# A change to a kernel

A Trainium2 kernel in raw Bass. Each change is traced through the code before it is run; then its result is given, and at the end why.

## The inputs

From the reference program:

~~~python
kernel_name = 'mk_adj_preln_d1_adj_r2_d31cf9'
_drawn_inputs = setup_inputs
def setup_inputs(seed: int=0):
    np.random.seed(seed)
    _w = jnp.asarray
    def _rec_inputs():
        import jax
        import jax.numpy as jnp
        _gk = jax.random.key(seed)
        x = 7.22e-05 + 1 * jax.random.normal(jax.random.fold_in(_gk, 1), (32, 256, 512), jnp.float32)
        _w = (1.0 + jnp.arange(256, dtype=jnp.float32)) ** (-0.5)
        _w = _w / _w.mean()
        _pij = jnp.clip(0.03125 * _w[:, None] * _w[None, :], 0.0, 1.0)
        _a = jax.random.uniform(jax.random.fold_in(_gk, 2), (32, 256, 256)) < _pij
        _a = jnp.logical_or(_a, jnp.swapaxes(_a, -1, -2))
        _a = jnp.logical_or(_a, jnp.eye(256, dtype=bool))
        _af = _a.astype(jnp.float32)
        _af = _af * jax.random.uniform(jax.random.fold_in(_gk, 3), (32, 256, 256), jnp.float32, 0.05, 4.42607)
        adj = _af
        return (x, adj)
    x, adj = _rec_inputs()
    def _L0_gnn_setup():
        import jax, jax.numpy as jnp
        import numpy as np
        NUM_HEADS = 16
        key = jax.random.key(seed)
        ks = jax.random.split(key, 7)
        B, N, D = (16, 256, 512)
        return {'x': jax.random.normal(ks[0], (B, N, D), dtype=jnp.float32), 'spatial_encoding': jax.random.normal(ks[1], (B, N, N), dtype=jnp.float32), 'edge_encoding': jax.random.normal(ks[2], (B, N, N), dtype=jnp.float32), 'Wq': jax.random.normal(ks[3], (D, D), dtype=jnp.float32) * D ** (-0.5), 'Wk': jax.random.normal(ks[4], (D, D), dtype=jnp.float32) * D ** (-0.5), 'Wv': jax.random.normal(ks[5], (D, D), dtype=jnp.float32) * D ** (-0.5), 'Wo': jax.random.normal(ks[6], (D, D), dtype=jnp.float32) * D ** (-0.5)}
    _L0_gnn_all = _L0_gnn_setup()
    _L0_gnn_in = {k: v for k, v in _L0_gnn_all.items() if k in ('Wq', 'Wk', 'Wv', 'Wo')}
    del _L0_gnn_all
    return {'x': x, 'adj': adj, 'L0_gnn_Wq': _L0_gnn_in['Wq'], 'L0_gnn_Wk': _L0_gnn_in['Wk'], 'L0_gnn_Wv': _L0_gnn_in['Wv'], 'L0_gnn_Wo': _L0_gnn_in['Wo']}
def setup_inputs(seed=0):
    import zlib
    import numpy as np
    out = dict(_drawn_inputs(seed))
    spreads = {}
    factors = {'L0_gnn_Wq': 2.92, 'L0_gnn_Wk': 2.868}
    for name, (base, spread) in spreads.items():
        noise = np.random.default_rng([zlib.crc32(name.encode()), seed]).standard_normal(out[name].shape)
        drawn = base * np.exp(spread * noise) if base else spread * noise
        out[name] = jnp.asarray(drawn.astype(out[name].dtype))
    for name, factor in factors.items():
        out[name] = (out[name] * factor).astype(out[name].dtype)
    return out
~~~

## The kernel

This version passes the check below. Parts that the changes do not touch are left out, as marked.

~~~python
from contextlib import ExitStack
import concourse.bass as bass
from concourse import mybir
ALU = mybir.AluOpType
ACT = mybir.ActivationFunctionType
AX_X = mybir.AxisListType.X
F32 = mybir.dt.float32
F32R = mybir.dt.float32r
F16 = mybir.dt.float16
I32 = mybir.dt.int32
P = 128
HEADS = 16
EPS = 1e-5
GREATEST = 3.4e38
EXPONENT = 0x7F800000
LEAST_SCALE = 2.0 ** -100
W_TOP, H_TOP = 2.0 ** 14, 2.0 ** 9
PRODUCTS = {"qk": 24, "v": 12, "y": 12, "h": 4, "o": 4}
JOBS = {
    0: [("qk", 3, 0, 0, 12)],
    1: [("qk", 3, 0, 12, 24), ("v", 2, 0, 0, 2)],
    2: [("v", 2, 0, 2, 12), ("v", 3, 0, 0, 3)],
    3: [("v", 3, 0, 3, 12), ("o", 1, -1, 0, 4)],
    4: [("h", 0, 1, 0, 4), ("y", 0, -1, 0, 6)],
    5: [("y", 0, -1, 6, 9), ("h", 1, 1, 0, 4), ("y", 0, -1, 9, 12)],
    6: [("qk", 0, 1, 0, 12)],
    7: [("qk", 0, 1, 12, 24)],
    8: [("qk", 1, 1, 0, 12)],
    9: [("qk", 1, 1, 12, 24)],
    10: [("qk", 2, 1, 0, 12)],
    11: [("qk", 2, 1, 12, 24)],
    12: [("y", 1, -1, 0, 6)],
    13: [("y", 1, -1, 6, 12), ("o", 0, 0, 0, 4)],
    14: [("v", 0, 1, 0, 12)],
    15: [("v", 1, 1, 0, 12)],
}
ORDER = [j[:2] for hh in range(HEADS) for j in JOBS[hh] if j[3] == 0]
BANK = {job: i % 2 for i, job in enumerate(ORDER)}
LAST_JOBS = {15: [("y", 0, 0, 0, 6), ("y", 1, 0, 0, 6)]}
PER_BATCH = {"h": 2, "qk": 4, "v": 4, "o": 2, "y": 2}
AHEAD = 3
SCORE_BANK = [hh % 3 for hh in range(HEADS - 1)] + [1]
def bank_before(hh):
    return next(n for n in range(1, HEADS) if SCORE_BANK[hh - n] == SCORE_BANK[hh])
def jobs_at(hh, first, last):
    here = [j for j in JOBS[hh] if not (first and j[2] < 0) and not (last and j[2] > 0)]
    return here + (LAST_JOBS.get(hh, []) if last else [])
def ended_before(hh, first, last):
    if hh:
        return [j[:3] for j in jobs_at(hh - 1, first, last)
                if j[4] == PRODUCTS[j[0]]]
    return [(kind, n, d - 1) for kind, n, d, _, end in JOBS[HEADS - 1]
            if end == PRODUCTS[kind] and not (first and d < 1)]
def attention_block(nc, x, adj, wq, wk, wv, wo_t, out):
    B, N, D = x.shape
    NT = N // P
    KT = D // P
    HD = D // HEADS
    G = P // HD
    HALF = D // 2
    HH = HEADS // 2
    VW = 2 * HD + 2
    ONES, LOW = HD, HD + 1
    FREE = 3 * HD
    PAIRS = HEADS // 2
    UNTOP = 1.0 / (W_TOP * H_TOP)
    HALF_SCALE = 0.5 * float(D) ** -0.5
    STACKED = 16 * 3
    assert NT == 2 and KT == 4 and G == 4 and HD == 32
    x_d = x.rearrange("b (t p) d -> b p t d", p=P)
    adj_d = adj.rearrange("b (t p) m -> b p t m", p=P)
    out_d = out.rearrange("b (t p) d -> b p t d", p=P)
    with ExitStack() as ctx:
        def sb(name, shape, dt=F32):
            return ctx.enter_context(nc.sbuf_tensor(name, shape, dt))
        def psum(name):
            return ctx.enter_context(nc.psum_tensor(name, [P, 512], F32))
        def sem(name):
            return ctx.enter_context(nc.semaphore(name))
        WQ, WK, WV = range(3)
# ... lines 81 to 84 left out
        TURNS = [(WQ, 0), (WK, 0), (WV, 0), (WV, 1), (WQ, 1), (WK, 1)]
        x_in = sb("x_in", [P, NT, D])
        x_res = sb("x_res", [P, NT, D])
# ... lines 88 to 94 left out
        adj_in = sb("adj_in", [P, NT, N])
        adj_now = sb("adj_now", [P, NT, N])
        minus = [sb(f"minus{i}", [P, 2, NT, N]) for i in range(2)]
        BOUND = N // 4
        bounds = sb("bounds", [P, 4, 2 * NT, BOUND + 1])
        fold1 = [sb(f"fold1_{i}", [P, 2 * NT, N // 2]) for i in range(2)]
        some = [sb(f"some{i}", [P, 2 * NT]) for i in range(2)]
        factor = [sb(f"factor{i}", [P, 2 * NT]) for i in range(2)]
        o_raw = [sb(f"o_raw{i}", [P, 2 * NT, VW - 1]) for i in range(2)]
        probs = [sb(f"probs{i}", [P, NT, N]) for i in range(2)]
        pT_hi = [sb(f"pT_hi{i}", [P, NT, N], F16) for i in range(4)]
        pT_lo = [sb(f"pT_lo{i}", [P, NT, N], F16) for i in range(4)]
        o = sb("o", [P, NT, D])
        oT_hi = sb("oT_hi", [P, KT, N], F32R)
        oT_lo = sb("oT_lo", [P, KT, N], F32R)
        w_scale = sb("w_scale", [P, 3, 3, KT])
        EXTENT, SCALE, UNSCALE = range(3)
# ... lines 112 to 117 left out
        minus_half = sb("minus_half", [P, NT])
        rstd = sb("rstd", [P, NT])
        ident = sb("ident", [P, P])
        s_ps = [psum(f"s_ps{i}") for i in range(3)]
        pT_ps = [psum(f"pT_ps{i}") for i in range(2)]
        o_ps = psum("o_ps")
        o_sums = o_ps[:, :].rearrange("p (q c) -> p q c", c=P)
        job_ps = [psum(f"job_ps{i}") for i in range(2)] + [s_ps[0]]
        turn_ps = [pT_ps, s_ps[0:2], [s_ps[2], o_ps]]
        w_loaded = [[sem(f"w_loaded{i}_{half}") for half in range(2)] for i in range(3)]
        wo_loaded = [sem(f"wo_loaded{half}") for half in range(2)]
        w_extent, w_scales = sem("w_extent"), sem("w_scales")
        w_scaled, w_turned = sem("w_scaled"), sem("w_turned")
        w_high, w_split = sem("w_high"), sem("w_split")
# ... lines 132 to 134 left out
        x_loaded, adj_loaded, res_loaded = sem("x_loaded"), sem("adj_loaded"), sem("res_loaded")
        adj_copied = sem("adj_copied")
# ... lines 137 to 142 left out
        o_scaled = sem("o_scaled")
        stacked = [sem(f"stacked{j}") for j in range(G)]
        scores_ready, shifted, exp_done = sem("scores_ready"), sem("shifted"), sem("exp_done")
        pT_ready, pT_high, pT_split = sem("pT_ready"), sem("pT_high"), sem("pT_split")
        pv_done, folded1 = sem("pv_done"), sem("folded1")
        folded2 = sem("folded2")
        some_ready, rcp_ready = sem("some_ready"), sem("rcp_ready")
# ... lines 150 to 155 left out
        def settled(engine, name):
            engine.sem_inc(went_on[name], 1)
        def weight_waits(engine, i, half):
            engine.wait_ge(w_split, TURNS.index((i, half)) + 1)
        def bank(kind, n, b):
            if isinstance(b, int) and (kind, n, b) == ("h", 1, 0):
                return 1 - BANK[kind, n]
            if isinstance(b, int) and (kind, n, b) == ("o", 1, B - 1):
                return 2
            return BANK[kind, n]
        def count(kind, n, b):
            return b * PER_BATCH[kind] + (n + 1)
        def head_no(b, hh):
            return b * HEADS + hh
        def stack_count(half, b):
            return b * (2 * STACKED) + STACKED * (half + 1)
        @block.sync
        def _(sp):
            def stack(half, b, first):
                sp.wait_ge(taken["qk"], count("qk", 2 * half + 1, b))
                settled(sp, "sp")
                if not first:
                    sp.wait_ge(scores_ready, head_no(b, 0) + (HH * (half + 1) - HEADS))
                    settled(sp, "sp")
                for j in range(G):
                    for r, pair in enumerate((slice(1, 3), slice(0, 3, 2), slice(1, 4, 2))):
                        sp.dma_start(qk_stack[HD * r:HD * (r + 1), half, j, :, :, :].bitcast(F32),
                                     qk_parts[HD * j:HD * (j + 1), half, pair, :, :].bitcast(F32)
                                     ).then_inc(stacked[j], 16)
            def load_tokens(b):
                sp.wait_ge(h_ready, b)
                settled(sp, "sp")
                sp.dma_start(x_in[:, :, :], x_d[b]).then_inc(x_loaded, 16)
# ... lines 189 to 194 left out
            for half in range(2):
                sp.dma_start(wo_in[half][:, :, :],
                             wo_t.rearrange("(k p) n -> p k n", p=P)[:, 2 * half:2 * half + 2, :]
                             ).then_inc(wo_loaded[half], 16)
            sp.dma_start(x_res[:, :, :], x_d[0]).then_inc(res_loaded, 16)
            load_tokens(1)
            stack(0, 0, True)
            def body(b, first, last):
                if not last:
                    sp.wait_ge(adj_copied, b + 1)
                    settled(sp, "sp")
                    sp.dma_start(adj_in[:, :, :], adj_d[b + 1]).then_inc(adj_loaded, 16)
                stack(1, b, first)
                if not (last or isinstance(b, int) and b + 2 == B):
                    load_tokens(b + 2)
                if not first:
                    store(b - 1, 0)
                if not last:
                    stack(0, b + 1, False)
                if not first:
                    store(b - 1, 1)
                    sp.dma_start(x_res[:, :, :], x_d[b]).then_inc(res_loaded, 16)
            def store(b, t):
                sp.wait_ge(y_ready, b * NT + (t + 1))
                settled(sp, "sp")
                sp.dma_start(out_d[b, :, t, :], y[:, t, :]).then_inc(stored[t], 16)
            body(0, True, False)
            with sp.Fori(1, B - 2) as b:
# ... lines 223 to 230 left out
        def _(pe):
# ... lines 232 to 288 left out
            def scores(b, hh, early=False):
                if hh % HH < G:
                    pe.wait_ge(stacked[hh % G], stack_count(hh // HH, b))
                if not early:
                    pe.wait_ge(shifted, head_no(b, hh) + (1 - bank_before(hh)))
                stack = qk_stack[:, hh // HH, hh % G, :, hh % HH // G, :]
                for t in range(NT):
                    end = nc.tensor.matmul(s_ps[SCORE_BANK[hh]][:, t * N:(t + 1) * N], stack[:, 0, t * P:(t + 1) * P],
                                           stack[:, 1, :], start=True, stop=True)
                end.then_inc(scores_ready, 1)
            def transpose_probs(b, hh, early):
                pe.wait_ge(exp_done, head_no(b, hh) + 1)
                if not early:
                    pe.wait_ge(pT_split, head_no(b, hh) - 1)
                for m in range(NT):
                    for t in range(NT):
                        end = nc.tensor.transpose(pT_ps[hh % 2][:, m * N + t * P:m * N + (t + 1) * P],
                                                  probs[hh % 2][:, t, m * P:(m + 1) * P], ident[:, :])
                end.then_inc(pT_ready, 1)
            def values(b, hh, early):
                if hh % HH == 0:
                    pe.wait_ge(taken["v"], count("v", 2 * (hh // HH) + 1, b))
                if hh % 2 == 0 and not early:
                    pe.wait_ge(factor_ready, b * PAIRS + hh // 2)
                pe.wait_ge(pT_split, head_no(b, hh) + 1)
                for t in range(NT):
                    q = (hh % 2) * NT + t
                    ps = o_ps[:, q * P:(q + 1) * P]
                    for m in range(NT):
                        hi = pT_hi[hh % 4][:, m, t * P:(t + 1) * P]
                        lo = pT_lo[hh % 4][:, m, t * P:(t + 1) * P]
                        v = v_parts[:, m, hh, :]
                        nc.tensor.matmul(ps[:, 0:LOW + HD], hi, v[:, 0:LOW + HD], start=m == 0, stop=False)
                        end = nc.tensor.matmul(ps[:, 0:HD + 1], lo, v[:, 0:HD + 1], start=False, stop=m == NT - 1)
                end.then_inc(pv_done, 1)
            def turn(i, half):
                at = TURNS.index((i, half))
                pe.wait_ge(w_scaled, at + 1)
                if at >= 3:
                    pe.wait_ge(w_split, at - 2)
                for k in range(KT):
                    for t in range(2):
                        col = (k % 2) * HALF + t * P
                        end = nc.tensor.transpose(turn_ps[at % 3][k // 2][:, col:col + P],
                                                  w_in[i][:, 2 * half + t, k * P:(k + 1) * P], ident[:, :])
                end.then_inc(w_turned, 1)
            pe.wait_ge(constants, 3)
            for n in range(2):
                job("h", n, 0, 0, 4, 0)
# ... lines 338 to 347 left out
            turn(WK, 1)
            weight_waits(pe, WV, 0)
            job("v", 0, 0, 0, 12, 0)
            weight_waits(pe, WK, 1)
            for hh in range(AHEAD):
                scores(0, hh, True)
            job("qk", 2, 0, 0, 24, 0)
            job("v", 1, 0, 0, 12, 0)
            def body(b, first, last):
                for hh in range(HEADS):
                    transpose_probs(b, hh, first and hh < 2)
                    if hh + AHEAD < HEADS:
                        scores(b, hh + AHEAD)
                    elif not last:
                        scores(b + 1, hh + AHEAD - HEADS)
                    for was in range(hh - 2, hh) if hh % 2 == 0 else ():
                        if was >= 0:
                            values(b, was, first and was < 2)
                        elif not first:
# ... lines 367 to 371 left out
            body(0, True, False)
            pe.wait_ge(wo_split, 2)
            with pe.Fori(1, B - 1) as b:
                body(b, False, False)
            body(B - 1, False, True)
            for hh in range(HEADS - 2, HEADS):
                values(B - 1, hh, False)
            job("o", 1, -1, 0, 4, B)
            for n in range(NT):
                job("y", n, -1, 6, 12, B)
        @block.scalar
        def _(act):
# ... lines 384 to 389 left out
            def high_weight(i, half):
                at = TURNS.index((i, half))
                act.wait_ge(w_turned, at + 1)
                for j in range(2):
                    end = nc.scalar.activation(w_hi[i][:, 2 * j:2 * j + 2, half * HALF:(half + 1) * HALF],
                                               turn_ps[at % 3][j][:, :].rearrange("p (k n) -> p k n", k=2), ACT.Copy)
                end.then_inc(w_high, 1)
            def high_out_weight(half):
                act.wait_ge(o_scaled, half + 1)
                nc.scalar.activation(wo_hi[:, 2 * half:2 * half + 2, :], wo_in[half][:, :, :],
                                     ACT.Copy).then_inc(wo_high, 1)
# ... lines 401 to 425 left out
            def copy_outputs(b, pair, early):
                act.wait_ge(pv_done, head_no(b, 2 * pair + 2))
                if not early:
                    act.wait_ge(o_ready, b * PAIRS + (pair - 1))
                nc.scalar.activation(o_raw[pair % 2][:, :, :],
                                     o_ps[:, :].rearrange("p (q c) -> p q c", c=P)[:, :, 0:LOW + HD],
                                     ACT.Copy).then_inc(o_copied, 1)
            def exponentials(b, hh, early):
                act.wait_ge(shifted, head_no(b, hh) + 1)
                if not early:
                    act.wait_ge(pT_ready, head_no(b, hh) - 1)
                for t in range(NT):
                    end = nc.scalar.activation(probs[hh % 2][:, t, :], minus[hh // 2 % 2][:, hh % 2, t, :], ACT.Exp,
                                               bias=bounds[:, hh // 2 % 4, 2 * (hh % 2) + t, BOUND:BOUND + 1],
                                               scale=-1.0)
                end.then_inc(exp_done, 1)
            def high_probs(b, hh, early):
                act.wait_ge(pT_ready, head_no(b, hh) + 1)
                if not early:
                    act.wait_ge(pv_done, head_no(b, hh) - 3)
                nc.scalar.activation(pT_hi[hh % 4][:, :, :], pT_ps[hh % 2][:, :].rearrange("p (m n) -> p m n", m=NT),
                                     ACT.Copy).then_inc(pT_high, 1)
            def copy_adj(b):
                act.wait_ge(adj_loaded, (b + 1) * 16)
                if not (isinstance(b, int) and b == 0):
                    act.wait_ge(shifted, head_no(b, 0))
                nc.scalar.activation(adj_now[:, :, :], adj_in[:, :, :], ACT.Copy).then_inc(adj_copied, 1)
            scale_weight(WQ, 0)
# ... lines 454 to 476 left out
            def body(b, first, last):
                for hh in range(HEADS):
                    if hh % 2:
                        if hh > 1:
                            copy_outputs(b, hh // 2 - 1, first and hh < 7)
                        elif not first:
                            copy_outputs(b - 1, PAIRS - 1, False)
                    if hh + 1 < HEADS:
                        exponentials(b, hh + 1, first and hh + 1 < 2)
                    elif not last:
                        exponentials(b + 1, 0, False)
                    for kind, n, d in ended_before(hh, first, last):
                        take(kind, n, b + d, first and (kind, d) in (("v", 0), ("qk", 0)))
                    if hh == HEADS - 3 and not last:
                        copy_adj(b + 1)
                    high_probs(b, hh, first and hh < 4)
            body(0, True, False)
            with act.Fori(1, B - 1) as b:
                body(b, False, False)
            body(B - 1, False, True)
            copy_outputs(B - 1, PAIRS - 1, False)
            take("o", 1, B - 1)
            for n in range(NT):
                take("y", n, B - 1)
        @block.vector
        def _(dve):
            def moments_of(b):
                dve.wait_ge(x_loaded, (b + 1) * 16)
                for t in range(NT):
                    end = nc.vector.bn_stats(stats[:, t, :], x_in[:, t, :])
                end.then_inc(stats_done, 1)
                dve.wait_ge(stats_done, b + 1)
                settled(dve, "dve")
                for t in range(NT):
                    end = nc.vector.bn_aggr(mean_var[:, t, :], stats[:, t, :])
                end.then_inc(moments, 1)
            def weight_scales(i, half):
                part = slice(2 * half, 2 * half + 2)
                at = 3 * TURNS.index((i, half))
                dve.wait_ge(w_loaded[i][half], 16)
                nc.vector.tensor_reduce(w_scale[:, i, EXTENT, part], w_in[i][:, part, :], AX_X, ALU.max,
                                        apply_absolute_value=True).then_inc(w_extent, 1)
                dve.wait_ge(w_extent, at + 1)
                nc.vector.tensor_scalar(w_scale[:, i, EXTENT, part], w_scale[:, i, EXTENT, part], LEAST_SCALE,
                                        1.0 / W_TOP, ALU.max, ALU.mult).then_inc(w_extent, 1)
                dve.wait_ge(w_extent, at + 2)
                nc.vector.tensor_scalar(w_scale[:, i, SCALE, part].bitcast(I32),
                                        w_scale[:, i, EXTENT, part].bitcast(I32),
                                        EXPONENT, None, ALU.bitwise_and).then_inc(w_extent, 1)
                dve.wait_ge(w_extent, at + 3)
                nc.vector.reciprocal(w_scale[:, i, UNSCALE, part], w_scale[:, i, SCALE, part]).then_inc(w_scales, 1)
# ... lines 528 to 533 left out
            def low_weight(i, half):
                at = TURNS.index((i, half))
                dve.wait_ge(w_high, at + 1)
                for j in range(2):
                    cols = slice(half * HALF, (half + 1) * HALF)
                    end = nc.vector.tensor_tensor(
                        w_lo[i][:, 2 * j:2 * j + 2, cols],
                        turn_ps[at % 3][j][:, :].rearrange("p (k n) -> p k n", k=2),
                        w_hi[i][:, 2 * j:2 * j + 2, cols], ALU.subtract)
                end.then_inc(w_split, 1)
            def take(kind, n, b):
                if kind == "y":
                    return
# ... lines 547 to 569 left out
            def shift(b, hh, early):
                pair = hh // 2
                if hh % 2 == 0 and not early:
                    dve.wait_ge(folded1, b * PAIRS + (pair - 1))
                    dve.wait_ge(exp_done, head_no(b, hh) - 2)
                if hh == 0:
                    dve.wait_ge(adj_copied, b + 1)
                dve.wait_ge(scores_ready, head_no(b, hh) + 1)
                settled(dve, "dve")
                for t in range(NT):
                    end = nc.vector.tensor_tensor_reduce(
                        out=minus[pair % 2][:, hh % 2, t, :], in0=s_ps[SCORE_BANK[hh]][:, t * N:(t + 1) * N],
                        in1=adj_now[:, t, :], scale=-2.0, scalar=GREATEST, op0=ALU.add, op1=ALU.min,
                        accum_out=bounds[:, pair % 4, 2 * (hh % 2) + t, BOUND:BOUND + 1])
                end.then_inc(shifted, 1)
            def low_probs(b, hh, early):
                dve.wait_ge(pT_high, head_no(b, hh) + 1)
                nc.vector.tensor_tensor(pT_lo[hh % 4][:, :, :], pT_ps[hh % 2][:, :].rearrange("p (m n) -> p m n", m=NT),
                                        pT_hi[hh % 4][:, :, :], ALU.subtract).then_inc(pT_split, 1)
            def any_nonzero(b, pair):
                dve.wait_ge(folded2, b * PAIRS + (pair + 1))
                nc.vector.tensor_reduce(some[pair % 2][:, :], bounds[:, pair % 4, :, :], AX_X, ALU.max,
                                        apply_absolute_value=True).then_inc(some_ready, 1)
                dve.wait_ge(o_copied, b * PAIRS + (pair + 1))
                nc.vector.reciprocal(o_sums[:, :, FREE], o_sums[:, :, ONES]).then_inc(rcp_ready, 1)
            def factors(b, pair, early):
                dve.wait_ge(some_ready, b * PAIRS + (pair + 1))
                dve.wait_ge(rcp_ready, b * PAIRS + (pair + 1))
                if not early:
                    dve.wait_ge(o_ready, b * PAIRS + (pair - 1))
                nc.vector.scalar_tensor_tensor(factor[pair % 2][:, :], some[pair % 2][:, :], 0.0,
                                               o_sums[:, :, FREE], ALU.not_equal, ALU.mult).then_inc(factor_ready, 1)
# ... lines 602 to 611 left out
            weight_scales(WV, 1)
            for n in range(2):
                take("qk", n, 0)
            low_weight(WV, 0)
            low_weight(WV, 1)
            weight_scales(WQ, 1)
            weight_scales(WK, 1)
# ... lines 619 to 623 left out
            take("qk", 2, 0)
            for hh in range(2):
                shift(0, hh, True)
            def body(b, first, last):
                for hh in range(HEADS):
                    if hh + 2 < HEADS:
                        shift(b, hh + 2, first and hh + 2 < 4)
                    elif not last:
                        shift(b + 1, hh + 2 - HEADS, False)
                    pair = None
                    if hh % 2 and not (first and hh == 1):
                        pair = (b, hh // 2 - 1) if hh > 1 else (b - 1, PAIRS - 1)
                        any_nonzero(*pair)
                    for kind, n, d in ended_before(hh, first, last):
                        take(kind, n, b + d)
                    if pair:
                        factors(*pair, first and hh < 6)
                    low_probs(b, hh, first and hh < 2)
                    if not last and hh == 0:
                        moments_of(b + 1)
            body(0, True, False)
            with dve.Fori(1, B - 1) as b:
                body(b, False, False)
            body(B - 1, False, True)
            any_nonzero(B - 1, PAIRS - 1)
            factors(B - 1, PAIRS - 1, False)
            take("o", 1, B - 1)
        @block.gpsimd
        def _(pool):
# ... lines 653 to 676 left out
            def divide(b, pair):
                pool.wait_ge(factor_ready, b * PAIRS + (pair + 1))
                nc.gpsimd.tensor_tensor(o_raw[pair % 2][:, :, 0:HD], o_raw[pair % 2][:, :, 0:HD],
                                        o_raw[pair % 2][:, :, LOW:LOW + HD], ALU.add).then_inc(o_added, 1)
                pool.wait_ge(o_added, b * PAIRS + (pair + 1))
                col = 2 * pair * HD
                nc.gpsimd.tensor_tensor(
                    o[:, :, col:col + 2 * HD].rearrange("p t (h d) -> p h t d", h=2),
                    o_raw[pair % 2][:, :, 0:HD].rearrange("p (h t) d -> p h t d", h=2),
                    factor[pair % 2][:, :].rearrange("p (h t) -> p h t", h=2).unsqueeze(3).to_broadcast([P, 2, NT, HD]),
                    ALU.mult).then_inc(o_ready, 1)
            def residual(b, t):
                if t == 0:
                    pool.wait_ge(res_loaded, (b + 1) * 16)
                pool.wait_ge(taken["y"], count("y", t, b))
                nc.gpsimd.tensor_tensor(y[:, t, :], y[:, t, :], x_res[:, t, :], ALU.add).then_inc(y_ready, 1)
            def fold(b, pair, early):
                src = minus[pair % 2][:, :, :, :].rearrange("p h t n -> p (h t) n")
                f1, f2 = fold1[pair % 2], bounds[:, pair % 4, :, 0:BOUND]
                pool.wait_ge(shifted, head_no(b, 2 * pair + 2))
                nc.gpsimd.tensor_tensor(f1[:, :, :], src[:, :, 0:N // 2], src[:, :, N // 2:N],
                                        ALU.add).then_inc(folded1, 1)
                pool.wait_ge(folded1, b * PAIRS + (pair + 1))
                if not early:
                    pool.wait_ge(some_ready, b * PAIRS + (pair - 1))
                nc.gpsimd.tensor_tensor(f2, f1[:, :, 0:N // 4], f1[:, :, N // 4:N // 2],
                                        ALU.add).then_inc(folded2, 1)
            def low_out_weight(half):
                pool.wait_ge(wo_high, half + 1)
                nc.gpsimd.tensor_tensor(wo_lo[:, 2 * half:2 * half + 2, :], wo_in[half][:, :, :],
                                        wo_hi[:, 2 * half:2 * half + 2, :].bitcast(F32),
                                        ALU.subtract).then_inc(wo_split, 1)
# ... lines 709 to 717 left out
            for half in range(2):
                low_out_weight(half)
            pool.wait_ge(wo_split, 2)
            fold(0, 0, True)
            def body(b, first, last):
                for hh in range(HEADS):
                    if hh % 2 == 1:
                        if hh + 2 < HEADS:
                            fold(b, hh // 2 + 1, first and hh // 2 + 1 < 2)
                        elif not last:
                            fold(b + 1, 0, False)
                        if hh > 1:
                            divide(b, hh // 2 - 1)
                        elif not first:
                            divide(b - 1, PAIRS - 1)
                    if not last and hh == 1:
                        normalise(b + 1, False)
                    for kind, n, d in ended_before(hh, first, last):
                        if kind == "y":
                            residual(b + d, n)
            body(0, True, False)
            with pool.Fori(1, B - 1) as b:
                body(b, False, False)
            body(B - 1, False, True)
            divide(B - 1, PAIRS - 1)
            for t in range(NT):
                residual(B - 1, t)
_OUT = (32, 256, 512)
def kernel(x, adj, L0_gnn_Wq, L0_gnn_Wk, L0_gnn_Wv, L0_gnn_Wo):
# ... lines 747 to 759 left out
    args = [nc.dram_tensor(name, a.shape, mybir.dt.from_np(a.dtype), kind="ExternalInput").ap()
            for name, a in laid_out.items()]
    out = nc.dram_tensor("out", _OUT, mybir.dt.float32, kind="ExternalOutput").ap()
# ... lines 763 to 766 left out
~~~

## The check

Each version is built for the chip and then run in the instruction-level simulator with its race detector on. The run must end, and the outputs must be finite and agree with the reference within bounds. A version can fail by a data race, a semaphore race, a deadlock, NaN or inf, wrong values, a read of memory that it has not written, or a refusal by the build. The simulator fills memory that was never written with NaN and refuses most reads of bytes that still belong to an earlier tile.

## Change 1, to the kernel above

~~~diff
--- before.py
+++ after.py
@@ -17,40 +17,40 @@
 W_TOP, H_TOP = 2.0 ** 14, 2.0 ** 9
 PRODUCTS = {"qk": 24, "v": 12, "y": 12, "h": 4, "o": 4}
 JOBS = {
-    0: [("qk", 3, 0, 0, 12)],
-    1: [("qk", 3, 0, 12, 24), ("v", 2, 0, 0, 2)],
+    0: [("qk", 3, 0, 0, 13)],
+    1: [("qk", 3, 0, 13, 24), ("v", 2, 0, 0, 2)],
     2: [("v", 2, 0, 2, 12), ("v", 3, 0, 0, 3)],
-    3: [("v", 3, 0, 3, 12), ("o", 1, -1, 0, 4)],
-    4: [("h", 0, 1, 0, 4), ("y", 0, -1, 0, 6)],
-    5: [("y", 0, -1, 6, 9), ("h", 1, 1, 0, 4), ("y", 0, -1, 9, 12)],
-    6: [("qk", 0, 1, 0, 12)],
-    7: [("qk", 0, 1, 12, 24)],
-    8: [("qk", 1, 1, 0, 12)],
-    9: [("qk", 1, 1, 12, 24)],
-    10: [("qk", 2, 1, 0, 12)],
-    11: [("qk", 2, 1, 12, 24)],
-    12: [("y", 1, -1, 0, 6)],
-    13: [("y", 1, -1, 6, 12), ("o", 0, 0, 0, 4)],
-    14: [("v", 0, 1, 0, 12)],
-    15: [("v", 1, 1, 0, 12)],
+    3: [("v", 3, 0, 3, 12), ("y", 0, -1, 0, 2)],
+    4: [("h", 0, 1, 0, 4), ("y", 0, -1, 2, 6)],
+    5: [("h", 1, 1, 0, 4), ("qk", 0, 1, 0, 6)],
+    6: [("qk", 0, 1, 6, 16), ("o", 1, -1, 0, 4)],
+    7: [("qk", 0, 1, 16, 24), ("qk", 1, 1, 0, 6)],
+    8: [("qk", 1, 1, 6, 18)],
+    9: [("qk", 1, 1, 18, 24), ("qk", 2, 1, 0, 8)],
+    10: [("qk", 2, 1, 8, 22)],
+    11: [("qk", 2, 1, 22, 24), ("y", 0, -1, 6, 11)],
+    12: [("y", 0, -1, 11, 12), ("y", 1, -1, 0, 5)],
+    13: [("y", 1, -1, 5, 12)],
+    14: [("o", 0, 0, 0, 4), ("v", 0, 1, 0, 10)],
+    15: [("v", 0, 1, 10, 12), ("v", 1, 1, 0, 12)],
 }
-ORDER = [j[:2] for hh in range(HEADS) for j in JOBS[hh] if j[3] == 0]
-BANK = {job: i % 2 for i, job in enumerate(ORDER)}
+BANK = {("qk", 3): 0, ("v", 2): 1, ("v", 3): 2, ("y", 0): 0, ("h", 0): 1, ("h", 1): 2, ("qk", 0): 1, ("o", 1): 2,
+        ("qk", 1): 2, ("qk", 2): 1, ("y", 1): 2, ("o", 0): 0, ("v", 0): 1, ("v", 1): 2}
 LAST_JOBS = {15: [("y", 0, 0, 0, 6), ("y", 1, 0, 0, 6)]}
+TAKEN_AT_ONCE = [("h", 0), ("h", 1)]
 PER_BATCH = {"h": 2, "qk": 4, "v": 4, "o": 2, "y": 2}
 AHEAD = 3
-SCORE_BANK = [hh % 3 for hh in range(HEADS - 1)] + [1]
-def bank_before(hh):
-    return next(n for n in range(1, HEADS) if SCORE_BANK[hh - n] == SCORE_BANK[hh])
 def jobs_at(hh, first, last):
     here = [j for j in JOBS[hh] if not (first and j[2] < 0) and not (last and j[2] > 0)]
     return here + (LAST_JOBS.get(hh, []) if last else [])
 def ended_before(hh, first, last):
     if hh:
         return [j[:3] for j in jobs_at(hh - 1, first, last)
-                if j[4] == PRODUCTS[j[0]]]
+                if j[4] == PRODUCTS[j[0]] and j[:2] not in TAKEN_AT_ONCE]
     return [(kind, n, d - 1) for kind, n, d, _, end in JOBS[HEADS - 1]
             if end == PRODUCTS[kind] and not (first and d < 1)]
+def ended_in(hh, first, last):
+    return [j[:3] for j in jobs_at(hh, first, last) if j[:2] in TAKEN_AT_ONCE]
 def attention_block(nc, x, adj, wq, wk, wv, wo_t, out):
     B, N, D = x.shape
     NT = N // P
@@ -101,9 +101,8 @@
         some = [sb(f"some{i}", [P, 2 * NT]) for i in range(2)]
         factor = [sb(f"factor{i}", [P, 2 * NT]) for i in range(2)]
         o_raw = [sb(f"o_raw{i}", [P, 2 * NT, VW - 1]) for i in range(2)]
-        probs = [sb(f"probs{i}", [P, NT, N]) for i in range(2)]
-        pT_hi = [sb(f"pT_hi{i}", [P, NT, N], F16) for i in range(4)]
-        pT_lo = [sb(f"pT_lo{i}", [P, NT, N], F16) for i in range(4)]
+        p_parts = [sb(f"p_parts{i}", [P, 2, NT, N], F16) for i in range(4)]
+        pT = [sb(f"pT{i}", [P, 2 * NT * NT, P], F16) for i in range(4)]
         o = sb("o", [P, NT, D])
         oT_hi = sb("oT_hi", [P, KT, N], F32R)
         oT_lo = sb("oT_lo", [P, KT, N], F32R)
@@ -118,12 +117,12 @@
         minus_half = sb("minus_half", [P, NT])
         rstd = sb("rstd", [P, NT])
         ident = sb("ident", [P, P])
-        s_ps = [psum(f"s_ps{i}") for i in range(3)]
-        pT_ps = [psum(f"pT_ps{i}") for i in range(2)]
+        s_ps = [psum(f"s_ps{i}") for i in range(2)]
+        probs = [psum(f"probs{i}") for i in range(2)]
         o_ps = psum("o_ps")
         o_sums = o_ps[:, :].rearrange("p (q c) -> p q c", c=P)
-        job_ps = [psum(f"job_ps{i}") for i in range(2)] + [s_ps[0]]
-        turn_ps = [pT_ps, s_ps[0:2], [s_ps[2], o_ps]]
+        job_ps = [psum(f"job_ps{i}") for i in range(3)]
+        turn_ps = [probs, s_ps]
         w_loaded = [[sem(f"w_loaded{i}_{half}") for half in range(2)] for i in range(3)]
         wo_loaded = [sem(f"wo_loaded{half}") for half in range(2)]
         w_extent, w_scales = sem("w_extent"), sem("w_scales")
@@ -143,7 +142,7 @@
         o_scaled = sem("o_scaled")
         stacked = [sem(f"stacked{j}") for j in range(G)]
         scores_ready, shifted, exp_done = sem("scores_ready"), sem("shifted"), sem("exp_done")
-        pT_ready, pT_high, pT_split = sem("pT_ready"), sem("pT_high"), sem("pT_split")
+        p_high, p_split, p_turned = sem("p_high"), sem("p_split"), sem("p_turned")
         pv_done, folded1 = sem("pv_done"), sem("folded1")
         folded2 = sem("folded2")
         some_ready, rcp_ready = sem("some_ready"), sem("rcp_ready")
@@ -158,10 +157,8 @@
         def weight_waits(engine, i, half):
             engine.wait_ge(w_split, TURNS.index((i, half)) + 1)
         def bank(kind, n, b):
-            if isinstance(b, int) and (kind, n, b) == ("h", 1, 0):
-                return 1 - BANK[kind, n]
             if isinstance(b, int) and (kind, n, b) == ("o", 1, B - 1):
-                return 2
+                return 1
             return BANK[kind, n]
         def count(kind, n, b):
             return b * PER_BATCH[kind] + (n + 1)
@@ -199,21 +196,32 @@
             sp.dma_start(x_res[:, :, :], x_d[0]).then_inc(res_loaded, 16)
             load_tokens(1)
             stack(0, 0, True)
+            def turn_probs(b, hh, early):
+                sp.wait_ge(p_split, head_no(b, hh) + 1)
+                if not early:
+                    sp.wait_ge(pv_done, head_no(b, hh) - 3)
+                settled(sp, "sp")
+                sp.dma_start_transpose(pT[hh % 4][:, :, :],
+                                       p_parts[hh % 4][:, :, :, :].rearrange("p a t n -> p (a t n)")
+                                       ).then_inc(p_turned, 16)
             def body(b, first, last):
-                if not last:
-                    sp.wait_ge(adj_copied, b + 1)
-                    settled(sp, "sp")
-                    sp.dma_start(adj_in[:, :, :], adj_d[b + 1]).then_inc(adj_loaded, 16)
-                stack(1, b, first)
-                if not (last or isinstance(b, int) and b + 2 == B):
-                    load_tokens(b + 2)
-                if not first:
-                    store(b - 1, 0)
-                if not last:
-                    stack(0, b + 1, False)
-                if not first:
-                    store(b - 1, 1)
-                    sp.dma_start(x_res[:, :, :], x_d[b]).then_inc(res_loaded, 16)
+                for hh in range(HEADS):
+                    turn_probs(b, hh, first and hh < 4)
+                    if hh == 0 and not last:
+                        sp.wait_ge(adj_copied, b + 1)
+                        settled(sp, "sp")
+                        sp.dma_start(adj_in[:, :, :], adj_d[b + 1]).then_inc(adj_loaded, 16)
+                        if not (isinstance(b, int) and b + 2 == B):
+                            load_tokens(b + 2)
+                    if hh == 1:
+                        stack(1, b, first)
+                    if hh == 9 and not last:
+                        stack(0, b + 1, False)
+                    if hh == 14 and not first:
+                        store(b - 1, 0)
+                    if hh == 15 and not first:
+                        store(b - 1, 1)
+                        sp.dma_start(x_res[:, :, :], x_d[b]).then_inc(res_loaded, 16)
             def store(b, t):
                 sp.wait_ge(y_ready, b * NT + (t + 1))
                 settled(sp, "sp")
@@ -290,33 +298,23 @@
                 if hh % HH < G:
                     pe.wait_ge(stacked[hh % G], stack_count(hh // HH, b))
                 if not early:
-                    pe.wait_ge(shifted, head_no(b, hh) + (1 - bank_before(hh)))
+                    pe.wait_ge(shifted, head_no(b, hh) - 1)
                 stack = qk_stack[:, hh // HH, hh % G, :, hh % HH // G, :]
                 for t in range(NT):
-                    end = nc.tensor.matmul(s_ps[SCORE_BANK[hh]][:, t * N:(t + 1) * N], stack[:, 0, t * P:(t + 1) * P],
+                    end = nc.tensor.matmul(s_ps[hh % 2][:, t * N:(t + 1) * N], stack[:, 0, t * P:(t + 1) * P],
                                            stack[:, 1, :], start=True, stop=True)
                 end.then_inc(scores_ready, 1)
-            def transpose_probs(b, hh, early):
-                pe.wait_ge(exp_done, head_no(b, hh) + 1)
-                if not early:
-                    pe.wait_ge(pT_split, head_no(b, hh) - 1)
-                for m in range(NT):
-                    for t in range(NT):
-                        end = nc.tensor.transpose(pT_ps[hh % 2][:, m * N + t * P:m * N + (t + 1) * P],
-                                                  probs[hh % 2][:, t, m * P:(m + 1) * P], ident[:, :])
-                end.then_inc(pT_ready, 1)
             def values(b, hh, early):
                 if hh % HH == 0:
                     pe.wait_ge(taken["v"], count("v", 2 * (hh // HH) + 1, b))
                 if hh % 2 == 0 and not early:
                     pe.wait_ge(factor_ready, b * PAIRS + hh // 2)
-                pe.wait_ge(pT_split, head_no(b, hh) + 1)
+                pe.wait_ge(p_turned, (head_no(b, hh) + 1) * 16)
                 for t in range(NT):
                     q = (hh % 2) * NT + t
                     ps = o_ps[:, q * P:(q + 1) * P]
                     for m in range(NT):
-                        hi = pT_hi[hh % 4][:, m, t * P:(t + 1) * P]
-                        lo = pT_lo[hh % 4][:, m, t * P:(t + 1) * P]
+                        hi, lo = (pT[hh % 4][:, (part * NT + t) * NT + m, :] for part in range(2))
                         v = v_parts[:, m, hh, :]
                         nc.tensor.matmul(ps[:, 0:LOW + HD], hi, v[:, 0:LOW + HD], start=m == 0, stop=False)
                         end = nc.tensor.matmul(ps[:, 0:HD + 1], lo, v[:, 0:HD + 1], start=False, stop=m == NT - 1)
@@ -324,12 +322,12 @@
             def turn(i, half):
                 at = TURNS.index((i, half))
                 pe.wait_ge(w_scaled, at + 1)
-                if at >= 3:
-                    pe.wait_ge(w_split, at - 2)
+                if at >= 2:
+                    pe.wait_ge(w_split, at - 1)
                 for k in range(KT):
                     for t in range(2):
                         col = (k % 2) * HALF + t * P
-                        end = nc.tensor.transpose(turn_ps[at % 3][k // 2][:, col:col + P],
+                        end = nc.tensor.transpose(turn_ps[at % 2][k // 2][:, col:col + P],
                                                   w_in[i][:, 2 * half + t, k * P:(k + 1) * P], ident[:, :])
                 end.then_inc(w_turned, 1)
             pe.wait_ge(constants, 3)
@@ -349,18 +347,18 @@
             weight_waits(pe, WV, 0)
             job("v", 0, 0, 0, 12, 0)
             weight_waits(pe, WK, 1)
-            for hh in range(AHEAD):
+            for hh in range(2):
                 scores(0, hh, True)
             job("qk", 2, 0, 0, 24, 0)
             job("v", 1, 0, 0, 12, 0)
+            scores(0, 2)
             def body(b, first, last):
                 for hh in range(HEADS):
-                    transpose_probs(b, hh, first and hh < 2)
                     if hh + AHEAD < HEADS:
                         scores(b, hh + AHEAD)
                     elif not last:
                         scores(b + 1, hh + AHEAD - HEADS)
-                    for was in range(hh - 2, hh) if hh % 2 == 0 else ():
+                    for was in range(hh - 4, hh - 2) if hh % 2 == 0 else ():
                         if was >= 0:
                             values(b, was, first and was < 2)
                         elif not first:
@@ -374,7 +372,7 @@
             with pe.Fori(1, B - 1) as b:
                 body(b, False, False)
             body(B - 1, False, True)
-            for hh in range(HEADS - 2, HEADS):
+            for hh in range(HEADS - 4, HEADS):
                 values(B - 1, hh, False)
             job("o", 1, -1, 0, 4, B)
             for n in range(NT):
@@ -392,7 +390,7 @@
                 act.wait_ge(w_turned, at + 1)
                 for j in range(2):
                     end = nc.scalar.activation(w_hi[i][:, 2 * j:2 * j + 2, half * HALF:(half + 1) * HALF],
-                                               turn_ps[at % 3][j][:, :].rearrange("p (k n) -> p k n", k=2), ACT.Copy)
+                                               turn_ps[at % 2][j][:, :].rearrange("p (k n) -> p k n", k=2), ACT.Copy)
                 end.then_inc(w_high, 1)
             def high_out_weight(half):
                 act.wait_ge(o_scaled, half + 1)
@@ -433,18 +431,18 @@
             def exponentials(b, hh, early):
                 act.wait_ge(shifted, head_no(b, hh) + 1)
                 if not early:
-                    act.wait_ge(pT_ready, head_no(b, hh) - 1)
+                    act.wait_ge(p_split, head_no(b, hh) - 1)
                 for t in range(NT):
-                    end = nc.scalar.activation(probs[hh % 2][:, t, :], minus[hh // 2 % 2][:, hh % 2, t, :], ACT.Exp,
+                    end = nc.scalar.activation(probs[hh % 2][:, t * N:(t + 1) * N], minus[hh // 2 % 2][:, hh % 2, t, :], ACT.Exp,
                                                bias=bounds[:, hh // 2 % 4, 2 * (hh % 2) + t, BOUND:BOUND + 1],
                                                scale=-1.0)
                 end.then_inc(exp_done, 1)
             def high_probs(b, hh, early):
-                act.wait_ge(pT_ready, head_no(b, hh) + 1)
+                act.wait_ge(exp_done, head_no(b, hh) + 1)
                 if not early:
-                    act.wait_ge(pv_done, head_no(b, hh) - 3)
-                nc.scalar.activation(pT_hi[hh % 4][:, :, :], pT_ps[hh % 2][:, :].rearrange("p (m n) -> p m n", m=NT),
-                                     ACT.Copy).then_inc(pT_high, 1)
+                    act.wait_ge(p_turned, (head_no(b, hh) - 3) * 16)
+                nc.scalar.activation(p_parts[hh % 4][:, 0, :, :], probs[hh % 2][:, :].rearrange("p (t n) -> p t n", t=NT),
+                                     ACT.Copy).then_inc(p_high, 1)
             def copy_adj(b):
                 act.wait_ge(adj_loaded, (b + 1) * 16)
                 if not (isinstance(b, int) and b == 0):
@@ -477,10 +475,10 @@
             def body(b, first, last):
                 for hh in range(HEADS):
                     if hh % 2:
-                        if hh > 1:
-                            copy_outputs(b, hh // 2 - 1, first and hh < 7)
+                        if hh > 3:
+                            copy_outputs(b, hh // 2 - 2, first and hh < 9)
                         elif not first:
-                            copy_outputs(b - 1, PAIRS - 1, False)
+                            copy_outputs(b - 1, PAIRS + hh // 2 - 2, False)
                     if hh + 1 < HEADS:
                         exponentials(b, hh + 1, first and hh + 1 < 2)
                     elif not last:
@@ -490,11 +488,14 @@
                     if hh == HEADS - 3 and not last:
                         copy_adj(b + 1)
                     high_probs(b, hh, first and hh < 4)
+                    for kind, n, d in ended_in(hh, first, last):
+                        take(kind, n, b + d)
             body(0, True, False)
             with act.Fori(1, B - 1) as b:
                 body(b, False, False)
             body(B - 1, False, True)
-            copy_outputs(B - 1, PAIRS - 1, False)
+            for pair in range(PAIRS - 2, PAIRS):
+                copy_outputs(B - 1, pair, False)
             take("o", 1, B - 1)
             for n in range(NT):
                 take("y", n, B - 1)
@@ -538,7 +539,7 @@
                     cols = slice(half * HALF, (half + 1) * HALF)
                     end = nc.vector.tensor_tensor(
                         w_lo[i][:, 2 * j:2 * j + 2, cols],
-                        turn_ps[at % 3][j][:, :].rearrange("p (k n) -> p k n", k=2),
+                        turn_ps[at % 2][j][:, :].rearrange("p (k n) -> p k n", k=2),
                         w_hi[i][:, 2 * j:2 * j + 2, cols], ALU.subtract)
                 end.then_inc(w_split, 1)
             def take(kind, n, b):
@@ -578,14 +579,14 @@
                 settled(dve, "dve")
                 for t in range(NT):
                     end = nc.vector.tensor_tensor_reduce(
-                        out=minus[pair % 2][:, hh % 2, t, :], in0=s_ps[SCORE_BANK[hh]][:, t * N:(t + 1) * N],
+                        out=minus[pair % 2][:, hh % 2, t, :], in0=s_ps[hh % 2][:, t * N:(t + 1) * N],
                         in1=adj_now[:, t, :], scale=-2.0, scalar=GREATEST, op0=ALU.add, op1=ALU.min,
                         accum_out=bounds[:, pair % 4, 2 * (hh % 2) + t, BOUND:BOUND + 1])
                 end.then_inc(shifted, 1)
-            def low_probs(b, hh, early):
-                dve.wait_ge(pT_high, head_no(b, hh) + 1)
-                nc.vector.tensor_tensor(pT_lo[hh % 4][:, :, :], pT_ps[hh % 2][:, :].rearrange("p (m n) -> p m n", m=NT),
-                                        pT_hi[hh % 4][:, :, :], ALU.subtract).then_inc(pT_split, 1)
+            def low_probs(b, hh):
+                dve.wait_ge(p_high, head_no(b, hh) + 1)
+                nc.vector.tensor_tensor(p_parts[hh % 4][:, 1, :, :], probs[hh % 2][:, :].rearrange("p (t n) -> p t n", t=NT),
+                                        p_parts[hh % 4][:, 0, :, :], ALU.subtract).then_inc(p_split, 1)
             def any_nonzero(b, pair):
                 dve.wait_ge(folded2, b * PAIRS + (pair + 1))
                 nc.vector.tensor_reduce(some[pair % 2][:, :], bounds[:, pair % 4, :, :], AX_X, ALU.max,
@@ -612,6 +613,7 @@
             weight_scales(WV, 1)
             for n in range(2):
                 take("qk", n, 0)
+            moments_of(1)
             low_weight(WV, 0)
             low_weight(WV, 1)
             weight_scales(WQ, 1)
@@ -624,29 +626,33 @@
             take("qk", 2, 0)
             for hh in range(2):
                 shift(0, hh, True)
-            def body(b, first, last):
+            def body(b, first, nearly, last):
                 for hh in range(HEADS):
                     if hh + 2 < HEADS:
                         shift(b, hh + 2, first and hh + 2 < 4)
                     elif not last:
                         shift(b + 1, hh + 2 - HEADS, False)
                     pair = None
-                    if hh % 2 and not (first and hh == 1):
-                        pair = (b, hh // 2 - 1) if hh > 1 else (b - 1, PAIRS - 1)
+                    if hh % 2 and not (first and hh < 4):
+                        pair = (b, hh // 2 - 2) if hh > 3 else (b - 1, PAIRS + hh // 2 - 2)
                         any_nonzero(*pair)
                     for kind, n, d in ended_before(hh, first, last):
                         take(kind, n, b + d)
                     if pair:
-                        factors(*pair, first and hh < 6)
-                    low_probs(b, hh, first and hh < 2)
-                    if not last and hh == 0:
-                        moments_of(b + 1)
-            body(0, True, False)
-            with dve.Fori(1, B - 1) as b:
-                body(b, False, False)
-            body(B - 1, False, True)
-            any_nonzero(B - 1, PAIRS - 1)
-            factors(B - 1, PAIRS - 1, False)
+                        factors(*pair, first and hh < 9)
+                    low_probs(b, hh)
+                    for kind, n, d in ended_in(hh, first, last):
+                        take(kind, n, b + d)
+                    if not (last or nearly) and hh == 6:
+                        moments_of(b + 2)
+            body(0, True, False, False)
+            with dve.Fori(1, B - 2) as b:
+                body(b, False, False, False)
+            body(B - 2, False, True, False)
+            body(B - 1, False, False, True)
+            for pair in range(PAIRS - 2, PAIRS):
+                any_nonzero(B - 1, pair)
+                factors(B - 1, pair, False)
             take("o", 1, B - 1)
         @block.gpsimd
         def _(pool):
@@ -698,7 +704,7 @@
                                         ALU.add).then_inc(folded1, 1)
                 pool.wait_ge(folded1, b * PAIRS + (pair + 1))
                 if not early:
-                    pool.wait_ge(some_ready, b * PAIRS + (pair - 1))
+                    pool.wait_ge(some_ready, b * PAIRS + (pair - 3))
                 nc.gpsimd.tensor_tensor(f2, f1[:, :, 0:N // 4], f1[:, :, N // 4:N // 2],
                                         ALU.add).then_inc(folded2, 1)
             def low_out_weight(half):
@@ -718,28 +724,31 @@
             for half in range(2):
                 low_out_weight(half)
             pool.wait_ge(wo_split, 2)
+            normalise(1, False)
             fold(0, 0, True)
-            def body(b, first, last):
+            def body(b, first, nearly, last):
                 for hh in range(HEADS):
                     if hh % 2 == 1:
                         if hh + 2 < HEADS:
-                            fold(b, hh // 2 + 1, first and hh // 2 + 1 < 2)
+                            fold(b, hh // 2 + 1, first and hh // 2 + 1 < 4)
                         elif not last:
                             fold(b + 1, 0, False)
-                        if hh > 1:
-                            divide(b, hh // 2 - 1)
+                        if hh > 3:
+                            divide(b, hh // 2 - 2)
                         elif not first:
-                            divide(b - 1, PAIRS - 1)
-                    if not last and hh == 1:
-                        normalise(b + 1, False)
+                            divide(b - 1, PAIRS + hh // 2 - 2)
+                    if not (last or nearly) and hh == 7:
+                        normalise(b + 2, False)
                     for kind, n, d in ended_before(hh, first, last):
                         if kind == "y":
                             residual(b + d, n)
-            body(0, True, False)
-            with pool.Fori(1, B - 1) as b:
-                body(b, False, False)
-            body(B - 1, False, True)
-            divide(B - 1, PAIRS - 1)
+            body(0, True, False, False)
+            with pool.Fori(1, B - 2) as b:
+                body(b, False, False, False)
+            body(B - 2, False, True, False)
+            body(B - 1, False, False, True)
+            for pair in range(PAIRS - 2, PAIRS):
+                divide(B - 1, pair)
             for t in range(NT):
                 residual(B - 1, t)
 _OUT = (32, 256, 512)
~~~

### Trace

1. Hunks in order.
 - `JOBS` is rescheduled. `BANK` becomes a table over three banks, `TAKEN_AT_ONCE` and `ended_in` appear, and `SCORE_BANK` goes.
 - `probs` moves to PSUM. `p_parts` and `pT` (F16, four slots) replace `pT_hi`/`pT_lo`. PSUM is split into `s_ps` 2, `probs` 2, `o_ps` 1, `job_ps` 3. `turn_ps` has two entries.
 - Semaphores `p_high, p_split, p_turned` replace three others. `bank` loses the h case, and the last o1 uses bank 1.
 - SP: `turn_probs` by transposing DMA; stacks, loads and stores move into a head loop.
 - PE: scores use `hh % 2`, `transpose_probs` goes, values lag four heads, and `turn` waits `at - 1`.
 - ACT and DVE: probability splitting, later pairs, `ended_in` takes, moments two batches ahead.
 - Pool: fold waits `pair - 3`, divides come later, normalise runs two batches ahead.

2. PSUM space and legality. The banks are 2+2+1+3 = 8, which is all of them. ACT writes `probs` as F32. `low_probs` takes one PSUM input and one SBUF input. No GpSimd instruction printed names PSUM. This closes.

3. Does the transpose give the right blocks? `p_parts` flattens as (a, t, n), 1024 columns, eight 128-wide blocks numbered `(part * NT + t) * NT + m`. `values` reads exactly that index, keys on partitions and queries along the free side. The element is 2 bytes, the source has 128 partitions, the destination is SBUF and the issuer is SP. The Trainium skill's page "DMA: Bandwidth & Descriptors" requires HWDGE, a 2-byte dtype and SBUF, and warns only of two transposing streams. Only SP transposes in printed lines. Legal.

4. Is each probability slot safe? For h = 4, `high_probs` waits `p_turned` 16, so head 0's source has been read. `turn_probs(4)` waits `pv_done` 1, so `pT[0]` has been consumed. `values` waits `(h+1)*16`. Could two transposes in flight share that count? `turn_probs(h+1)` needs only `p_split` h+2, so DMAs h and h+1 can overlap on `p_turned`. The same DMA page says a shared count may pass early when two are in flight. For `values(0)`, threshold 16 could mix transposes 0 and 1. This is a real suspicion of a semaphore or data race; whether the detector counts a DMA's increment as one step is not settled by printed code. The passing code shares `stacked[j]` among 3 DMAs but waits for their total (48), which differs. It stays open.

5. Do the exp banks clash? `exponentials(h)` waits `p_split` h-1, so head h-2 has been split by DVE. DVE reads after `p_high`. The two engines never touch one bank together. Closed by those waits.

6. Weight turns. Turn 2 reuses `turn_ps[0]` and waits `w_split` 1; turn 5 waits 4. Could turn 4 deadlock on `w_split` 3? Its `w_scaled` 5 presumably follows `weight_scales(WQ, 1)`, which DVE issues after `low_weight(WV, 0)` and `low_weight(WV, 1)`, so nothing new is added. `scale_weight` is partly left out. Scores begin after `weight_waits(pe, WK, 1)`, which frees `s_ps` and `probs`.

7. Steady-state job banks by head. Bank 0: qk3 0-1 (taken 2), y0 3-12 (taken 13), o0 14 (taken 15). Bank 1: v2 1-2 (taken 3), h0 4 (taken at once), qk0 5-7, qk2 9-11, v0 14-15. Bank 2: v3 2-3, h1 5, o1 6, qk1 7-9, y1 12-13, v1 15. Each predecessor has its take before the next start. The waits inside `job` are left out.

8. Progress. At PE head 10, `values(6)` needs factor pair 2, which DVE makes at head 9 from copies ACT makes at head 9. `stack(0, b+1)` at SP head 9 waits for qk1, taken at ACT/DVE head 10, which needs only `p_turned` up to head 6. No cycle.

9. Normalisation. `moments_of(1)` and `normalise(1)` sit in the prologue, then b+2 for b = 0..B-3, so every batch occurs once. `load_tokens(b + 2)` waits `h_ready` b+2. Closes as far as printed.

10. Bounds. `fold(4)` waits `some_ready` 1, and `shift(8)` at DVE head 6 follows `factors` of pair 0 at head 5, which waited for `some_ready` 1. Closes.

11. First trip of the takes. `ended_before(0, True, False)` evaluates `JOBS[15]`, filtered by `end == PRODUCTS[kind] and not (first and d < 1)`. Before, that list held only `("v", 1, 1, 0, 12)`, giving `("v", 1, 0)`. Who took v0 of batch 0? The old body never did: `ended_before(15)` gave `("v", 0, 1)`, batch 1. Yet `values(0, 0)` waits `count("v", 1, 0)` = 2, so the passing prologue must take v0 of batch 0. Those prologue lines are left out and no hunk alters them.
 After, `JOBS[15]` is `[("v", 0, 1, 10, 12), ("v", 1, 1, 0, 12)]`; both end at 12 with d = 1. Body 0, head 0 now yields `("v", 0, 0)` and `("v", 1, 0)` on ACT and DVE, so v0 of batch 0 is taken twice.

12. Consequences. PE's prologue runs `job("v", 0, 0, 0, 12, 0)` in bank 1, then `job("qk", 2, 0, 0, 24, 0)` also in bank 1. The second take of v0 therefore reads bank 1 with qk2's data in it. Then PE head 1 starts v2 in bank 1. Its expected predecessor there is qk2, already taken; a wait for qk2's take does not cover the repeated reads. Thresholds for v0 of batch 0 were met by the first take, so waits between ACT's high part and DVE's low part no longer order the repeated writes and reads of `v_parts`. If each take increments once, as `count` implies, `taken["v"]` runs one ahead: threshold 2 passes after the duplicate, before v1 is in. The bodies of `take` and `job` are partly left out, so the exact first pair is not fixed.

13. Weighing. The duplicate take is certain from the printed schedule and strikes in body 0, head 0. With the detector on, unordered accesses to `v_parts` or job bank 1 should be reported before wrong values are compared. The shared `p_turned` count is second and only possible. The forecast is a data race.

Verdict before the run: it fails with a data race (chance of passing: 8 in 100).

### Result

The version failed with a data race.

~~~text
PsumBankConflict: PSUM bank conflict (core 0): DVE READ(job_ps1) and the earlier Activation READ(job_ps1) both use PSUM bank 6, partitions 0-31, and nothing orders them: the earlier instruction is Activation instruction #41 and engine DVE is only synchronized with Activation instructions through #35.
Prior Instruction I-2101 : ACT Activation wait:S[ended_v]>=1 out=[dt.float16@v_parts_set:[[2112, 128], [66, 8], [1, 32]]] in=[dt.float32@job_ps1_set:[[512, 128], [1, 256]], 0, 0.00000011920928955078125, 0] func=ActivationFunctionType.Copy  update:S[high_v]++1
Current Instruction I-2867 : DVE TensorScalarPtr wait:S[high_v]>=1 out=[dt.float16@v_parts_set+33:[[2112, 128], [66, 8], [1, 32]]] in=[dt.float32@job_ps1_set:[[512, 128], [1, 256]], 0.00000011920928955078125, dt.float16@v_parts_set:[[2112, 128], [66, 8], [1, 32]]] op0=AluOpType.mult reverse0=False op1=AluOpType.subtract reverse1=False apply_transpose=False is_tensor_scalar_addr=False is_scalar_tensor_tensor=True is_tensor_tensor_scan=False negate_second_output=False  update:S[taken_v]++1
~~~

## Trying a fix

Steps 11 and 12 found this: ACT #41 reads `job_ps1` for the duplicate v0 take. The message's `ended_v`>=1 and DVE's `high_v`>=1 are already met by the first take, so neither orders the pair; DVE knows ACT only through #35. Only v0 needs filtering; v1 still belongs there.

~~~diff
--- before.py
+++ after.py
@@ -49,5 +49,5 @@
                 if j[4] == PRODUCTS[j[0]] and j[:2] not in TAKEN_AT_ONCE]
     return [(kind, n, d - 1) for kind, n, d, _, end in JOBS[HEADS - 1]
-            if end == PRODUCTS[kind] and not (first and d < 1)]
+            if end == PRODUCTS[kind] and not (first and (d < 1 or (kind, n) == ("v", 0)))]
 def ended_in(hh, first, last):
     return [j[:3] for j in jobs_at(hh, first, last) if j[:2] in TAKEN_AT_ONCE]
~~~

Body 0, head 0 again takes only v1 of batch 0 on ACT and DVE, while every later batch still takes v0 and v1 there, so the `v` counts match `count`. The patch adds no wait and no space. The risk is what the first fault hid: `p_turned` is raised by transposes h and h+1 with no order between them, which step 4 left open, and the left-out bank waits in `job`. Chance of passing: 38 in 100.

The patched version failed with a semaphore race.

~~~text
SemaphoreRace: PE (I-832) waits for semaphore $153 p_turned >= 16, which can be met by SP (I-82) (incremented it to 16) and also by SP (I-91) (incremented it to 32): on hardware the wait may pass after either.
~~~

### A second try, on top of the first

The duplicate take is gone and the fault that it hid shows, the one step 4 left open. PE's wait `p_turned` >= 16 is `values` for head 0. SP's I-82 raises the count to 16 and I-91 to 32, but `turn_probs` of head 1 waits only for `p_split` 2, not for head 0's transpose or for PE's wait. The shared `p_turned` of change 1 set this off. `high_probs` of head 4 has the same threshold and the same doubt. A repair must let only one unconsumed transpose raise a count. One semaphore per slot does so and keeps transposes overlapping: head h + 4 is issued after `pv_done` h + 1, hence after PE's wait, and after `p_split` h + 5, hence after ACT's. The counts become (4b + hh // 4 + 1) * 16 for PE and (4b + hh // 4) * 16 for ACT.

~~~diff
--- before.py
+++ after.py
@@ -143,5 +143,6 @@
         stacked = [sem(f"stacked{j}") for j in range(G)]
         scores_ready, shifted, exp_done = sem("scores_ready"), sem("shifted"), sem("exp_done")
-        p_high, p_split, p_turned = sem("p_high"), sem("p_split"), sem("p_turned")
+        p_high, p_split = sem("p_high"), sem("p_split")
+        p_turned = [sem(f"p_turned{i}") for i in range(4)]
         pv_done, folded1 = sem("pv_done"), sem("folded1")
         folded2 = sem("folded2")
@@ -204,5 +205,5 @@
                 sp.dma_start_transpose(pT[hh % 4][:, :, :],
                                        p_parts[hh % 4][:, :, :, :].rearrange("p a t n -> p (a t n)")
-                                       ).then_inc(p_turned, 16)
+                                       ).then_inc(p_turned[hh % 4], 16)
             def body(b, first, last):
                 for hh in range(HEADS):
@@ -310,5 +311,5 @@
                 if hh % 2 == 0 and not early:
                     pe.wait_ge(factor_ready, b * PAIRS + hh // 2)
-                pe.wait_ge(p_turned, (head_no(b, hh) + 1) * 16)
+                pe.wait_ge(p_turned[hh % 4], (b * 4 + (hh // 4 + 1)) * 16)
                 for t in range(NT):
                     q = (hh % 2) * NT + t
@@ -441,5 +442,5 @@
                 act.wait_ge(exp_done, head_no(b, hh) + 1)
                 if not early:
-                    act.wait_ge(p_turned, (head_no(b, hh) - 3) * 16)
+                    act.wait_ge(p_turned[hh % 4], (b * 4 + hh // 4) * 16)
                 nc.scalar.activation(p_parts[hh % 4][:, 0, :, :], probs[hh % 2][:, :].rearrange("p (t n) -> p t n", t=NT),
                                      ACT.Copy).then_inc(p_high, 1)
~~~

Each batch raises each slot's semaphore four times by 16, so both counts name exactly the transpose of that slot, and its next increment follows both waits on the previous one. Three more semaphores are needed, which fit if the left-out lines use few. No wait is added, so no new cycle arises. The remaining risk is a third fault in the rescheduled jobs or in their left-out bank waits. Chance of passing: 66 in 100.

The patched version passed the check.

The last run confirms both patches: the duplicate take stayed away and the race on `p_turned` is gone. The patched version was not run on a chip. The second try is too strict in "A repair must let only one unconsumed transpose raise a count": one shared semaphore would also do if each transpose were issued only after the one before had completed, since its increment would then follow the increments that the wait counted. The patch cures the fault, because each slot's next transpose already follows both waits on the last one. It adds no wait, gives up only three more semaphores, and keeps overlap among the four slots. That the prologue takes v0 rested on left-out lines, which the runs bear out.

## Why change 1 failed

A wait on a level that is already reached orders the waiter after the work that raised the level, and after nothing later, as the first message and the code show. Before the change `JOBS[15]` held only v1, so testing d alone sufficed.

The second fault has its own rule: when several DMAs raise one semaphore, an increment that a wait does not count is safe only when ordered after that wait or after the increments it counted. Issue order on SP gives neither, since a transpose's packets may be spread over DMA engines that nothing orders. Before the change `pT_split` was raised by DVE, in its own order.

On a chip (not run) the PSUM page says ACT and DVE reads overlapping in one bank and quadrant collide. Even without overlap, the second copy would put `qk` products, which `BANK` also places in bank 1, into `v_parts`.

The trace in hindsight. Step 11 decided it: it evaluated `ended_before(0, True, False)` on the new `JOBS[15]` and found v0 of batch 0 taken twice. Step 12 named the passed thresholds and job bank 1, which is where the first message points. Its `taken["v"]` and prologue-bank claims rested on left-out `take` and `job`; that message confirms `taken_v`++ and `job_ps1` for v0.

Step 4 raised the second fault and left it open; the run of the first try settled it as a semaphore race. The same step's "so head 0's source has been read" is false: with the shared count, part or all of that 16 could come from head 1's transpose. Its "needs only `p_split` h+2" is false from head 4 on, where `turn_probs(h+1)` also waits for `pv_done` h-2; that wait does not cover transpose h either, so the doubt stood. Step 13 called the doubt "only possible"; it was enough to fail a version by itself.

Step 8 is false in "needs only `p_turned` up to head 6": `high_probs` at head 9 waits (9 - 3) * 16, six transposes, heads 0 through 5. Its finding of no cycle stands. Step 3 is false in "warns only of two transposing streams": the same page also warns of a transpose beside remote writes. No printed line makes a remote write, so its finding stands.

The patched version gives each of the four slots its own semaphore.

To carry over. When a schedule table moves a job's end into the last slot, evaluate the helper that carries completions into the next trip for the first trip too, and compare its list with what the prologue already took. When several DMAs raise one semaphore, check for each wait that every increment it does not count is ordered after that wait or after the increments it counts.
